# A change to a kernel

A Trainium2 kernel in raw Bass. Each change is traced through the code before it is run; then its result is given, and at the end why.

## The inputs

From the reference program:

~~~python
kernel_name = 'mk_gnn_resnorm_d4_gnn_r64_5759e9'
~~~

The reference program's inputs, by name, type and shape:

~~~text
x: float32 [100000, 32]
src: int32 [25000]
dst: int32 [25000]
edge_attr3_2x32: float32 [25000, 2, 32]
edge_attr_3: float32 [25000, 3]
edge_attr_32: float32 [25000, 32]
edge_weight: float32 [25000]
L0_gnn_w1: float32 [1, 64]
L0_gnn_b1: float32 [64]
L0_gnn_w2: float32 [64, 384]
L0_gnn_b2: float32 [384]
L2_gnn_W1: float32 [96, 64]
L2_gnn_b1: float32 [64]
L2_gnn_W2: float32 [64, 32]
L2_gnn_b2: float32 [32]
L3_gnn_W1: float32 [32, 32]
L3_gnn_b1: float32 [32]
L3_gnn_W2s: float32 [32, 64]
L3_gnn_b2s: float32 [64]
L3_gnn_W2d: float32 [32, 64]
L3_gnn_b2d: float32 [64]
L3_gnn_attn: float32 [1, 2, 32]
~~~

## The kernel

This version passes the check below. Parts that the changes do not touch are left out, as marked.

~~~python
from contextlib import ExitStack
from math import pi, sqrt
import concourse.bass as bass
from concourse import mybir
N_NODES, FEAT = 100000, 32
N_EDGES = 25000
P = 128
T = -(-N_EDGES // P)
E_PAD = P * T
FULL = N_EDGES // T
REST = N_EDGES - FULL * T
LOG_LO = 7
HI = -(-(N_NODES >> LOG_LO) // 16) * 16
PAD_DST, PAD_NEXT = 131071, 131070
SKIP = 1 << 20
HID0, PATHS = 64, 384
HEADS, HF = 2, 64
# ... lines 18 to 29 stand in the diff
MSG = GATHER_CHUNK * FEAT
D_ROWS = 60
D_CHUNKS = N_NODES // (P * D_ROWS)
D_TAIL = N_NODES - D_CHUNKS * P * D_ROWS
TAIL_P, TAIL_ROWS = D_TAIL // 4, 4
NODE_STEPS = 11
N_WEIGHT_LOADS = 20
UNIT_ROWS = 12
D_UNITS = D_ROWS // UNIT_ROWS
def gnn_kernel(nc, x, src, dst, r_feat, rel, edge_attr, edge_weight, w1, b1, w2, b2,
               m_w1, m_b1, m_w2, m_b2, g_w1, g_b1, g_w2s, g_b2s, g_w2d, g_b2d, attn, out):
    f32, i32, f16 = mybir.dt.float32, mybir.dt.int32, mybir.dt.float16
    ALU, ACT, AX = mybir.AluOpType, mybir.ActivationFunctionType, mybir.AxisListType.X
    with ExitStack() as ctx:
        def sb(name, shape, dt=f32):
            return ctx.enter_context(nc.sbuf_tensor(name, shape, dt))
        def sem(name):
            return ctx.enter_context(nc.semaphore(name))
# ... lines 48 to 53 stand in the diff
        A_msg = sb("A_msg", [P, T, FEAT])
        A_sum = sb("A_sum", [P, T, FEAT])
        A_tmp = sb("A_tmp", [P, T, FEAT])
# ... lines 57 to 59 left out
        def carver(of):
            at = [0]
            def carve(parts, *dims, dt=f32):
                n = 1
                for d in dims:
                    n *= d
                words = n if dt in (f32, i32) else n // 2
                view = of[0:parts, at[0]:at[0] + words]
                at[0] += words
                assert at[0] <= of.shape[1]
                if dt is not f32:
                    view = view.bitcast(dt)
                if len(dims) == 2:
                    view = view.rearrange("p (a b) -> p a b", b=dims[1])
                if len(dims) == 3:
                    view = view.rearrange("p (a b c) -> p a b c", b=dims[1], c=dims[2])
                return view
            return carve
        src_i = sb("src_i", [P, T], i32)
        dst_i = sb("dst_i", [P, T], i32)
        nxt_i = sb("nxt_i", [P, T], i32)
        pos_i = sb("pos_i", [P, T], i32)
# ... lines 82 to 86 left out
        same = sb("same", [P, T])
        same_pen = sb("same_pen", [P, T])
        in_first = sb("in_first", [P, T])
        in_first_pen = sb("in_first_pen", [P, T])
        in_final = sb("in_final", [P, T])
        dinv = sb("dinv", [P, T])
        stat = sb("stat", [P, T])
        std = sb("std", [P, T])
# ... lines 95 to 100 stand in the diff
        rows = sb("rows", [32, 8, P])
        diag = sb("diag", [P, P])
# ... lines 103 to 105 left out
        carry = sb("carry", [P, 32])
# ... lines 107 to 123 left out
        banks = [ctx.enter_context(nc.psum_tensor(f"bank_{b}", [P, 512], f32)) for b in range(8)]
        loaded_dst, loaded_src, loaded_edges = sem("loaded_dst"), sem("loaded_src"), sem("loaded_edges")
        loaded_w, pads_ready = sem("loaded_w"), sem("pads_ready")
        pool_seq, consts_ready, dve_seq = sem("pool_seq"), sem("consts_ready"), sem("dve_seq")
        src_rows = [sem(f"src_rows_{c}") for c in range(CHUNKS)]
        dst_rows, pos_rows = sem("dst_rows"), sem("pos_rows")
        var_ready, std_ready = sem("var_ready"), sem("std_ready")
        centered, squared = sem("centered"), sem("squared")
# ... lines 132 to 138 left out
        cw_done, cw_copied = sem("cw_done"), sem("cw_copied")
        pre_ready, pre_turned = sem("pre_ready"), sem("pre_turned")
# ... lines 141 to 152 stand in the diff
        a_act, a_used = sem("a_act"), sem("a_used")
        quad_rows = [[sem(f"quad_rows_{k}_{s}") for s in range(SLOTS)] for k in (3, 4)]
# ... lines 155 to 164 left out
        cv = carver(A_msg[:].rearrange("p t f -> p (t f)"))
        hi_hot = cv(P, HIST_SLOTS * 2, HI, dt=f16)
        cv = carver(A_sum[:].rearrange("p t f -> p (t f)"))
        lo_hot = cv(P, HIST_SLOTS * 4, P, dt=f16)
        lo_far = cv(P, HIST_SLOTS, P, dt=f16)
        cv = carver(work_flat)
# ... lines 171 to 176 left out
        g5 = cv(P, GATHER_CHUNK, 8, 5)
        vec_a = cv(P, GATHER_CHUNK, 24)
# ... lines 179 to 188 stand in the diff
        pos_zero = cv(P, HI)
        pos_int_t = cv(P, 7, P, dt=i32)
# ... lines 191 to 194 left out
        cv = carver(work_flat)
# ... lines 196 to 198 left out
        cv = carver(tmp_flat)
# ... lines 200 to 203 left out
        cv = carver(tmp_flat)
        msgT = cv(P, SLOTS, GATHER_CHUNK * FEAT)
        edge_no = small2[:, 0, :].bitcast(i32)
# ... lines 207 to 215 left out
        def bcast(ap, n):
            return ap.unsqueeze(len(ap.shape)).to_broadcast(list(ap.shape) + [n])
        def mid(ap, n):
            return ap.unsqueeze(1).to_broadcast([ap.shape[0], n, ap.shape[1]])
        main = "(p t) -> p t"
        main3 = "(p t) f -> p t f"
        def pipeline(eng, *steps):
            lag = len(steps) - 1
            def turn(i, parity):
                for k, step in enumerate(steps):
                    if step is None or isinstance(i, int) and not 0 <= i - k < QUADS:
                        continue
                    step(i - k, (parity - k) % SLOTS)
# ... lines 229 to 237 left out
        def in_turn(*steps):
            for i in range(CHUNKS + len(steps) - 1):
# ... lines 240 to 255 stand in the diff
        def node_rows(ap, c, parts):
            if parts == P:
                return ap[bass.ds(c * (P * D_ROWS), P * D_ROWS), :].rearrange("(p r) f -> p r f", p=P)
            return ap[D_CHUNKS * P * D_ROWS:N_NODES, :].rearrange("(p r) f -> p r f", p=parts)
        def node_units(slot, n_rows):
            if n_rows == TAIL_ROWS:
                return [(0, slot, TAIL_ROWS)]
            return [(j, (slot + j) % SLOTS, UNIT_ROWS) for j in range(D_UNITS)]
        block = ctx.enter_context(nc.Block())
        @block.sync
        def _(sp):
            sp.wait_ge(pads_ready, 1)
            for tile, ap, off, done in ((src_i, src, 0, loaded_src), (dst_i, dst, 0, loaded_dst),
                                        (nxt_i, dst, 1, loaded_dst)):
                n = REST - off
                sp.dma_start(tile[0:FULL, :], ap[off:off + FULL * T].rearrange(main, t=T)).then_inc(done, 16)
                sp.dma_start(tile[FULL:FULL + 1, 0:n],
                             ap[off + FULL * T:off + FULL * T + n].rearrange("(p t) -> p t", p=1)).then_inc(done, 16)
            sp.dma_start(ew[0:FULL, 0:T], edge_weight[0:FULL * T].rearrange(main, t=T)).then_inc(loaded_edges, 16)
            sp.dma_start(ew[FULL:FULL + 1, 0:REST],
                         edge_weight[FULL * T:N_EDGES].rearrange("(p t) -> p t", p=1)).then_inc(loaded_edges, 16)
# ... lines 277 to 282 stand in the diff
                (w1rep[:, 0:HID0], w1[0, :].partition_broadcast(P)), (b1col[0:HID0, :], b1.rearrange(col, b=1)),
# ... lines 284 to 292 left out
            ):
                sp.dma_start(to, of).then_inc(loaded_w, 16)
            sp.wait_ge(pos_int, 1)
            table = pos_table.rearrange("(h l) a -> h (l a)", l=P)
# ... lines 297 to 299 left out
            sp.dma_start(table[whole * P:HI, :], pos_int_t[0:HI - whole * P, whole, :]).then_inc(pos_stored, 16)
            def exchange(k, of):
                sp.wait_ge(table_ready, k + 1)
                sp.dma_start(tables[k].rearrange(main3, t=T), of[:]).then_inc(table_stored, 16)
# ... lines 304 to 317 stand in the diff
                sp.wait_ge(a_used, q + 1)
                sp.dma_start(rf[0:FULL, slot], edges[0:FULL * T, :].rearrange("(p t) f -> p t f", t=T)
                             [:, bass.ds(q * 4, 4), :]).then_inc(rf_in[slot], 16)
# ... lines 321 to 335 left out
        def _(pool):
# ... lines 337 to 345 left out
            pool.memset(A_src[:], 0.0).then_inc(pads_ready, 1)
# ... lines 347 to 350 left out
            pool.memset(ident[:], 0.0).then_inc(pool_seq, 1)
# ... lines 352 to 357 stand in the diff
            def gather(column, of, idx, limit, done, columns=range(T)):
                for t in columns:
                    pool.indirect_dma_start(
                        out=column(t), out_offset=None, in_=of,
                        in_offset=bass.IndirectOffsetOnAxis(ap=idx[:, t:t + 1], axis=0),
                        bounds_check=limit, oob_is_err=False).then_inc(done(t), 16)
# ... lines 364 to 382 stand in the diff
                        pool.wait_ge(here, 64 * (q // SLOTS))
                    gather(lambda t: A_src[:, t, :], tables[k], pos_i, E_PAD - 1, lambda t: here,
                           range(4 * q, 4 * q + 4))
            for slot in range(SLOTS):
                pool.wait_ge(n_stored[slot], 16 * (D_CHUNKS // 2 + 1))
            for t in range(T):
                if t % GATHER_CHUNK == 0:
                    pool.wait_ge(final_ready, t // GATHER_CHUNK + 1)
# ... lines 391 to 395 left out
        def _(act):
            done = {"root": 0, "square": 0}
            def next_root(scale, bias=True):
                done["root"] += 1
                act.wait_ge(var_ready, done["root"])
                nc.scalar.activation(std[:], stat[:], ACT.Sqrt, scale=scale,
                                     bias=eps_t[:] if bias else 0.0).then_inc(std_ready, 1)
            def next_square(of):
                done["square"] += 1
                act.wait_ge(centered, done["square"])
# ... lines 406 to 411 stand in the diff
                    slot = k % HIST_SLOTS
# ... lines 413 to 415 left out
                    nc.scalar.activation(far, iota16[:, 0:P], ACT.Abs, bias=minus_lo[:, t]).then_inc(lo_seq, 1)
                    act.wait_ge(lo_seq, i * HIST_UNITS + (k + 1))
                    nc.scalar.activation(lo_hot[:, 4 * slot + 2, :], far, ACT.Relu,
                                         scale=minus_val_hi[:, t], bias=val_hi[:, t])
                    nc.scalar.activation(lo_hot[:, 4 * slot + 3, :], far, ACT.Relu,
                                         scale=minus_val_lo[:, t], bias=val_lo[:, t]).then_inc(lo_ready, 1)
            act.wait_ge(loaded_w, 16 * N_WEIGHT_LOADS)
            act.sem_inc(hid_ready, SLOTS)
            with act.Fori(0, T // 4) as i:
                for slot in range(SLOTS):
# ... lines 426 to 428 left out
                    nc.scalar.activation(hidT[:, slot, :], banks[slot][0:HID0 + 1, 0:2 * P], ACT.Relu,
                                         bias=b1col[:]).then_inc(hid_ready, 1)
# ... lines 431 to 469 stand in the diff
                act.wait_ge(n_stored[slot], 16 * (D_CHUNKS // 2 + 1))
            act.sem_inc(e_catT, SLOTS)
            act.sem_inc(e_hT, SLOTS)
            def bring_src(q, slot):
                act.wait_ge(quad_rows[0][slot], q * 32 + (64 - 32 * slot))
                act.wait_ge(e_turned, q + 1)
                nc.scalar.copy(cat[:, slot, :, 0:32], A_src[:, bass.ds(q * 4, 4), :]).then_inc(e_cat, 1)
# ... lines 477 to 534 left out
        def _(pe):
            def turn(out_ap, in_ap, n):
                return nc.tensor.transpose(out_ap, in_ap, ident[0:n, 0:n])
            seams = {"n": 0}
            def seam(width):
                seams["n"] += 1
                pe.wait_ge(ends_ready, 2 + seams["n"])
                turn(banks[6][0:width, 0:P], end_col[:, 0:width], P).then_inc(ends_turned, 1)
                pe.wait_ge(carry_ready, seams["n"])
                turn(banks[7][:, 0:width], seam_shift[0:width, :], width).then_inc(carry_turned, 1)
            pe.wait_ge(consts_ready, 1)
# ... lines 546 to 551 stand in the diff
            half = HI // 2
# ... lines 553 to 555 left out
            pe.sem_inc(onehots_used, HIST_SLOTS)
# ... lines 557 to 576 left out
            pe.sem_inc(pre_turned, SLOTS)
            pe.sem_inc(radial_ready, SLOTS)
            pe.wait_ge(pos_int, 1)
            def turn_pre(u, slot):
                pe.wait_ge(pre_ready, u + 1)
                pe.wait_ge(hid_ready, u + 1)
                for j in range(2):
                    last = turn(banks[slot][0:HID0 + 1, j * P:(j + 1) * P], pre[:, slot, j, :], P)
# ... lines 585 to 591 stand in the diff
                    pe.wait_ge(radial_used, u + 1)
                    for j in range(2):
                        last = nc.tensor.matmul(banks[2 + 2 * slot + j][:, 0:PATHS], hidT[:, slot, j * P:(j + 1) * P],
                                                w2fold[:], start=True, stop=True)
# ... lines 596 to 603 stand in the diff
                pe.wait_ge(n_loaded[slot], half * 16 + 16)
                for j, s, nr in node_units(slot, n_rows):
                    u = c * D_UNITS + j
                    pe.wait_ge(n_xt, u + 1)
                    for k in range(nr // 4):
                        r = j * UNIT_ROWS + 4 * k
                        last = turn(banks[s][:, k * parts:(k + 1) * parts],
                                    n_x[0:parts, slot, r:r + 4, :].rearrange("p r f -> p (r f)"), parts)
                    last.then_inc(n_turned, 1)
                    pe.wait_ge(n_xt, u + (1 + SLOTS))
                    pe.wait_ge(n_bank, u + 1)
                    for k in range(nr // 4):
                        for w in range(2):
                            last = nc.tensor.matmul(banks[2 + 2 * w + s][0:parts, k * P:(k + 1) * P],
                                                    n_xT[:, s, k * parts:(k + 1) * parts],
                                                    nodes_w[:, w * P:(w + 1) * P], start=True, stop=True)
# ... lines 620 to 626 stand in the diff
            pe.sem_inc(e_v, SLOTS)
# ... lines 628 to 693 left out
        def _(v):
            count = {"seq": 0, "root": 0, "square": 0, "ends": 0, "turned": 0, "carry": 0}
            def step(ins):
                count["seq"] += 1
                ins.then_inc(dve_seq, 1)
                v.wait_ge(dve_seq, count["seq"])
            def done(ins, s, n):
                ins.then_inc(s, 1)
                v.wait_ge(s, n)
            def tt(o, a, b, op):
                return v.tensor_tensor(out=o, in0=a, in1=b, op=op)
            def ts(o, a, s1, op0, s2=None, op1=None):
                if op1 is None:
                    return v.tensor_scalar(o, a, s1, None, op0)
                return v.tensor_scalar(o, a, s1, s2, op0, op1)
            def stt(o, a, s, b, op0, op1):
                return v.scalar_tensor_tensor(out=o, in0=a, scalar=s, in1=b, op0=op0, op1=op1)
            def total(o, a, op=ALU.add):
                return v.tensor_reduce(out=o, in_=a, axis=AX, op=op)
            def root(ins):
                count["root"] += 1
                done(ins, var_ready, count["root"])
                v.wait_ge(std_ready, count["root"])
                step(v.reciprocal(std[:], std[:]))
            def norm(a):
# ... lines 719 to 721 left out
                done(tt(a[:], a[:], bcast(stat[:], FEAT), ALU.add), centered, count["square"])
                v.wait_ge(squared, count["square"])
# ... lines 724 to 730 stand in the diff
                w = slice(0, width)
                flip = slice(None, None, -1) if back else slice(None)
                step(v.tensor_tensor_scan(out=seam_state[w, flip], data0=rows[w, state_row, flip],
                                          data1=banks[6][w, 0:P][:, flip], initial=first, op0=op0, op1=op1))
# ... lines 735 to 737 left out
                if back:
                    ins = tt(seam_shift[w, 0:P - 1], seam_state[w, 1:P], rows[w, carry_row, 0:P - 1], op0)
                else:
                    ins = tt(seam_shift[w, 1:P], seam_state[w, 0:P - 1], rows[w, carry_row, 1:P], op0)
                done(ins, carry_ready, count["carry"])
# ... lines 743 to 754 stand in the diff
                step(scan(to, of, same, ALU.mult, ALU.add, 0.0))
                step(seam(to, of.shape[2], 0, 1, in_first, ALU.mult, ALU.add, 0.0))
# ... lines 757 to 759 left out
            def spread(to, of, tmp):
                step(tt(tmp[:], of[:], bcast(is_last[:], of.shape[2]), ALU.mult))
                step(scan(to, tmp, not_last, ALU.mult, ALU.add, 0.0, back=True))
                step(seam(to, of.shape[2], 4, 5, in_final, ALU.mult, ALU.add, 0.0, back=True))
            v.memset(A_dst[:], 0.0).then_inc(gather_ok, 1)
# ... lines 765 to 780 left out
            for k, e in enumerate((T - 1, 0)):
                count["ends"] += 1
                done(ts(diag[:], ident[:], dst_f[:, e:e + 1], ALU.mult), ends_ready, count["ends"])
                v.wait_ge(ends_turned, count["ends"])
# ... lines 785 to 788 left out
            step(tt(rows[:, 1, 1:P], last_row[:, 0:P - 1], first_row[:, 1:P], ALU.is_equal))
            step(ts(rows[:, 2:4, :], rows[:, 0:2, :], -1.0, ALU.add, BIG, ALU.mult))
# ... lines 791 to 796 stand in the diff
            for to, of in ((0, 1), (1, 2), (2, 0), (3, 1), (4, 2)):
                ins = tt(unit[:, :, to], rel_t[:, :, of], std[:], ALU.mult)
# ... lines 799 to 833 left out
            step(ts(hi_digit, hi_digit, -1.0, ALU.add))
# ... lines 835 to 840 stand in the diff
            step(ts(nxt_i[:], edge_no, LOG_LO, ALU.arith_shift_right))
            ts(val_hi, nxt_i[:], float(P), ALU.mult)
# ... lines 843 to 855 left out
            for h in range(2):
                at, sum_h = slice(h * HI // 2, (h + 1) * HI // 2), banks[6 + h][:, 0:HI // 2]
                step(ts(pos_zero[:, at], sum_h, 0.0, ALU.is_equal, float(SKIP), ALU.mult))
                ins = stt(pos_f[:, at], sum_h, -1.0, pos_zero[:, at], ALU.add, ALU.add)
# ... lines 860 to 863 left out
            done(v.tensor_copy(pos_int_t[0:HI - 6 * P, 6, :], banks[5][0:HI - 6 * P, 2 * P:3 * P]), pos_int, 1)
# ... lines 865 to 870 stand in the diff
            v.sem_inc(prod_used, SLOTS)
            for c in range(CHUNKS):
                v.wait_ge(src_rows[c], 16 * GATHER_CHUNK)
# ... lines 874 to 914 left out
                step(tt(vec_out, beta, a4, ALU.add))
                step(tt(a4, n_at(2), g5[:, :, :, 1:4], ALU.mult))
# ... lines 917 to 958 stand in the diff
                    v.wait_ge(n_std, c * 4 + k)
                    nstep(v.reciprocal(tmp, dev))
                n_in = [0]
                def nstep(ins):
                    n_in[0] += 1
                    ins.then_inc(node_seq, 1)
                    v.wait_ge(node_seq, c * NODE_STEPS + n_in[0])
                v.wait_ge(n_bank, c * D_UNITS + (n_unit + SLOTS))
# ... lines 967 to 976 left out
                done(tt(o, o, mid(gb1c[0:parts], n_rows), ALU.add), n_z, c + 1)
                v.wait_ge(n_zsq, c + 1)
# ... lines 979 to 994 stand in the diff
            for slot in range(SLOTS):
                v.wait_ge(n_stored[slot], 16 * (D_CHUNKS // 2 + 1))
            step(v.memset(hidT2[HID0:HID0 + 1], 1.0))
            v.sem_inc(e_vused, SLOTS)
            def quad(a, q):
                return a[:, bass.ds(q * 4, 4), :]
            def bring_dst(q, slot):
                v.wait_ge(e_turned, q + 1)
                v.tensor_copy(cat[:, slot, :, 32:64], quad(A_sum, q))
                v.tensor_copy(cat[:, slot, :, 64:96], quad(A_tmp, q)).then_inc(e_catd, 1)
# ... lines 1005 to 1092 left out
~~~

## The check

Each version is built for the chip and then run in the instruction-level simulator with its race detector on. The run must end, and the outputs must be finite and agree with the reference within bounds. A version can fail by a data race, a semaphore race, a deadlock, NaN or inf, wrong values, a read of memory that it has not written, or a refusal by the build. The simulator fills memory that was never written with NaN and refuses most reads of bytes that still belong to an earlier tile. The race detector takes semaphore waits and drains, with what follows from them, as order. Queue order serves between TensorE's matmuls and transposes, except in the row-tile case below; on another engine it does not order a compute instruction's write after an earlier compute instruction's read, whatever the distance. It also counts as data races, when nothing orders them, two engines on one PSUM bank and 32-partition quadrant, reads included; two matmuls from different row tiles of one tiling mode into one bank and quadrant; and two Pool instructions in which different Q7 cores both read or both write the same 16 partitions, the cores being counted from each operand's start partition. A wait on an engine's compute instruction covers its earlier compute instructions. Most reads of SBUF or PSUM bytes last written under another tensor's name are refused, padding included.

## Change 1, to the kernel above

~~~diff
--- before.py
+++ after.py
@@ -18,12 +18,15 @@
 EPS = 1e-5
 BIG = 1e38
 NEG_SLOPE = 0.2
+FEW = 64
+TOP = -(-T // 8) * 8
 SLOTS = 2
 Y0, C1 = 0.5 / sqrt(pi), sqrt(3 / (4 * pi))
 K1, K2 = C1 / sqrt(6), sqrt(3 / (8 * pi))
 NORM0, NORM1 = sqrt(4 * pi) / sqrt(16), sqrt(4 * pi) * sqrt(3) / sqrt(32)
 GATHER_CHUNK = 28
 CHUNKS = T // GATHER_CHUNK
+SHORT_AFTER = 5
 HIST_UNITS = GATHER_CHUNK // 2
 HIST_SLOTS = HIST_UNITS // 2
 QUADS = T // 4
@@ -48,6 +51,8 @@
         def dram(name, shape, dt=f32):
             return nc.dram_tensor(name, shape, dt).ap()
         pos_table = dram("pos_table", (HI * P, 1), i32)
+        short_rows = dram("short_rows", (E_PAD, 1), i32)
+        edge_sums = dram("edge_sums", (E_PAD, FEAT))
         tables = [dram(f"table_{k}", (E_PAD, FEAT)) for k in range(5)]
         A_dst = sb("A_dst", [P, T, FEAT])
         A_src = sb("A_src", [P, T, FEAT])
@@ -95,6 +100,12 @@
         r3 = sb("r3", [P, T])
         small = sb("small", [P, 4, T])
         small2 = sb("small2", [P, 4, T])
+        idx_short = nxt_i
+        idx_next = sb("idx_next", [P, T], i32)
+        out_short = sb("out_short", [P, T], i32)
+        same_short, in_first_short, dinv_short = small[:, 1, :], small[:, 2, :], small[:, 3, :]
+        n_short = sb("n_short", [1, 1], i32)
+        row_base = sb("row_base", [P, 1])
         ident = sb("ident", [P, P])
         ones = sb("ones", [P, 32])
         eps_t = sb("eps_t", [P, 1])
@@ -141,12 +152,16 @@
         hid_ready, radial_ready, radial_used = sem("hid_ready"), sem("radial_ready"), sem("radial_used")
         table_ready, table_stored, rows_in = sem("table_ready"), sem("table_stored"), sem("rows_in")
         gather_ok = sem("gather_ok")
+        zeros_stored, count_ready, count_turned = sem("zeros_stored"), sem("count_ready"), sem("count_turned")
+        short_ready, short_stored = sem("short_ready"), sem("short_stored")
+        few_done, rest_done, short_in = sem("few_done"), sem("rest_done"), sem("short_in")
+        acc_ready, sums_in = sem("acc_ready"), sem("sums_in")
         n_loaded = [sem(f"n_loaded_{s}") for s in range(SLOTS)]
         n_turned, n_xt, n_mm = sem("n_turned"), sem("n_xt"), sem("n_mm")
         n_bank = sem("n_bank")
         n_var, n_std, n_z, n_zsq, n_out = sem("n_var"), sem("n_std"), sem("n_z"), sem("n_zsq"), sem("n_out")
         n_stored = [sem(f"n_stored_{s}") for s in range(SLOTS)]
-        ea_in, tmp_free = sem("ea_in"), sem("tmp_free")
+        ea_in = sem("ea_in")
         e_cat, e_catd, e_turned, e_catT = sem("e_cat"), sem("e_catd"), sem("e_turned"), sem("e_catT")
         e_h, e_hT, e_v, e_vused = sem("e_h"), sem("e_hT"), sem("e_v"), sem("e_vused")
         a_cat, a_turned, a_catT, a_mm = sem("a_cat"), sem("a_turned"), sem("a_catT"), sem("a_mm")
@@ -179,10 +194,15 @@
         cv = carver(work_flat)
         n_x = cv(P, SLOTS, D_ROWS, FEAT)
         n_o = cv(P, SLOTS, D_ROWS, FEAT)
-        n_q = cv(P, D_ROWS, FEAT)
-        n_xT = cv(P, SLOTS, 3 * P)
-        n_s = cv(P, 4, D_ROWS)
+        n_q = cv(P, SLOTS, D_ROWS, FEAT)
+        n_s = cv(P, SLOTS * 4, D_ROWS)
+        n_xT = small2[:].rearrange("p a t -> p (a t)")[:, 0:SLOTS * 3 * P].rearrange("p (s w) -> p s w", s=SLOTS)
+        cv = carver(A_sum[:].rearrange("p t f -> p (t f)"))
+        keys, top, top_i = cv(P, 3, T), cv(P, 3, TOP), cv(P, 3, TOP, dt=i32)
+        kept, run, before, run_end, spare = cv(P, T), cv(P, T), cv(P, T), cv(P, T), cv(P, TOP)
+        flag, short_row_i = cv(P, TOP), cv(P, T, dt=i32)
         cv = carver(tmp_flat)
+        deg, left = cv(P, T), cv(P, T)
         unit = cv(P, T, 5)
         w2raw = cv(HID0 + 1, PATHS)
         pos_f = cv(P, HI)
@@ -240,16 +260,17 @@
                 for k, step in enumerate(steps):
                     if 0 <= i - k < CHUNKS:
                         step(i - k)
-        NODE_PAIRS = [(0, 2, False), (2, 4, False), (4, D_CHUNKS // 2, True)]
+        NODE_PAIRS = [(0, 2, False), (2, 4, False), (4, 6, False), (6, D_CHUNKS // 2, True)]
         assert D_CHUNKS % 2 == 1 and D_UNITS % 2 == 1
         def node_chunks(eng, body, first, last, tail):
             if first == 0:
                 body(0, 0, 0, P, D_ROWS)
                 body(1, 0, 1, P, D_ROWS)
                 first = 1
-            with eng.Fori(first, last) as i:
-                body(i * 2, i, 0, P, D_ROWS)
-                body(i * 2 + 1, i, 1, P, D_ROWS)
+            if last > first:
+                with eng.Fori(first, last) as i:
+                    body(i * 2, i, 0, P, D_ROWS)
+                    body(i * 2 + 1, i, 1, P, D_ROWS)
             if tail:
                 body(D_CHUNKS - 1, D_CHUNKS // 2, 0, P, D_ROWS)
                 body(D_CHUNKS, D_CHUNKS // 2, 1, TAIL_P, TAIL_ROWS)
@@ -277,6 +298,8 @@
             sp.dma_start(rel_t[0:FULL], rel[0:FULL * T, :].rearrange(main3, t=T)).then_inc(loaded_edges, 16)
             sp.dma_start(rel_t[FULL:FULL + 1, 0:REST],
                          rel[FULL * T:N_EDGES, :].rearrange("(p t) f -> p t f", p=1)).then_inc(loaded_edges, 16)
+            sp.wait_ge(gather_ok, 1)
+            sp.dma_start(edge_sums.rearrange(main3, t=T), A_dst[:]).then_inc(zeros_stored, 16)
             row, col = "(a b) -> a b", "(a b) -> a b"
             for to, of in (
                 (w2raw[0:HID0, :], w2), (w2raw[HID0:HID0 + 1, :], b2.rearrange(row, a=1)),
@@ -304,14 +327,26 @@
             def load_nodes(c, half, slot, parts, n_rows):
                 sp.wait_ge(n_turned, c * D_UNITS + D_UNITS)
                 sp.dma_start(n_x[0:parts, slot, 0:n_rows, :], node_rows(x, c, parts)).then_inc(n_loaded[slot], 16)
-            for k, (first, last, tail) in enumerate(NODE_PAIRS):
-                exchange(k, A_tmp)
-                node_chunks(sp, load_nodes, first, last, tail)
-            exchange(3, A_dst)
-            sp.wait_ge(tmp_free, 1)
+            sp.wait_ge(short_ready, 1)
+            sp.dma_start(short_rows.rearrange("(p t) a -> p (t a)", t=T), short_row_i).then_inc(short_stored, 16)
+            n = sp.value_load(n_short[0:1, 0:1], min_val=0, max_val=T)
+            exchange(0, A_tmp)
+            node_chunks(sp, load_nodes, *NODE_PAIRS[0])
+            for k in (1, 2):
+                sp.wait_ge(table_ready, k + 1)
+                table = tables[k].rearrange(main3, t=T)
+                with sp.If(n > FEW):
+                    sp.dma_start(table, A_sum[:]).then_inc(table_stored, 16)
+                with sp.Else():
+                    sp.dma_start(table[:, 0:FEW, :], A_sum[:, 0:FEW, :]).then_inc(table_stored, 16)
+                node_chunks(sp, load_nodes, *NODE_PAIRS[k])
+            node_chunks(sp, load_nodes, *NODE_PAIRS[3])
+            sp.wait_ge(short_in, 5)
+            sp.dma_start(A_msg[:], edge_sums.rearrange(main3, t=T)).then_inc(sums_in, 16)
             sp.dma_start(A_tmp[0:FULL], edge_attr[0:FULL * T, :].rearrange(main3, t=T)).then_inc(ea_in, 16)
             sp.dma_start(A_tmp[FULL:FULL + 1, 0:REST, :],
                          edge_attr[FULL * T:N_EDGES, :].rearrange("(p t) f -> p t f", p=1)).then_inc(ea_in, 16)
+            exchange(3, A_dst)
             exchange(4, A_dst)
             edges = r_feat.rearrange("e h f -> e (h f)")
             def load_rf(q, slot, rest_row):
@@ -352,6 +387,7 @@
             pool.wait_ge(pool_seq, 1)
             pool.affine_select(out=ident[:], in_=ident[:], compare_op=ALU.not_equal, fill=1.0, base=0,
                                pattern=[[-1, P]], channel_multiplier=1)
+            pool.iota(left, pattern=[[-1, T]], base=T, channel_multiplier=0, allow_small_or_imprecise_dtypes=True)
             pool.iota(edge_no, pattern=[[1, T]], base=1, channel_multiplier=T)
             pool.iota(iota16, pattern=[[1, HI]], base=0, channel_multiplier=0,
                       allow_small_or_imprecise_dtypes=True).then_inc(consts_ready, 1)
@@ -364,19 +400,42 @@
             pool.wait_ge(loaded_src, 32)
             pool.wait_ge(pads_ready, 1)
             gather(lambda t: A_src[:, t, :], x, src_i, N_NODES - 1, lambda t: src_rows[t // GATHER_CHUNK])
-            pool.wait_ge(loaded_dst, 64)
-            pool.wait_ge(gather_ok, 1)
-            gather(lambda t: A_dst[:, t, :], x, dst_i, N_NODES - 1, lambda t: dst_rows)
             pool.wait_ge(pos_stored, 32)
             gather(lambda t: pos_i[:, t:t + 1], pos_table, src_i, N_NODES - 1, lambda t: pos_rows)
-            pool.wait_ge(pos_rows, 16 * T)
-            for k in range(5):
+            pool.wait_ge(loaded_dst, 64)
+            pool.wait_ge(zeros_stored, 16)
+            gather(lambda t: A_dst[:, t, :], x, dst_i, N_NODES - 1, lambda t: dst_rows)
+            pool.wait_ge(short_ready, 1)
+            n = pool.value_load(n_short[0:1, 0:1], min_val=0, max_val=T)
+            turns = [0]
+            def short_columns(move):
+                turns[0] += 1
+                for t in range(FEW):
+                    move(t).then_inc(few_done, 16)
+                with pool.If(n > FEW):
+                    for t in range(FEW, T):
+                        move(t).then_inc(rest_done, 16)
+                    pool.wait_ge(rest_done, 16 * (T - FEW) * turns[0])
+                pool.wait_ge(few_done, 16 * FEW * turns[0])
+                pool.sem_inc(short_in, 1)
+            def take_short(column, of, idx):
+                return lambda t: pool.indirect_dma_start(
+                    out=column(t), out_offset=None, in_=of,
+                    in_offset=bass.IndirectOffsetOnAxis(ap=idx[:, t:t + 1], axis=0),
+                    bounds_check=E_PAD - 1, oob_is_err=False)
+            pool.wait_ge(short_stored, 16)
+            short_columns(take_short(lambda t: idx_next[:, t:t + 1], short_rows, idx_short))
+            for k in range(3):
                 pool.wait_ge(table_stored, 16 * (k + 1))
                 pool.wait_ge(gather_ok, k + 2)
-                if k < 3:
-                    gather(lambda t: A_msg[:, t, :], tables[k], pos_i, E_PAD - 1, lambda t: rows_in)
-                    pool.wait_ge(rows_in, 16 * T * (k + 1))
-                    continue
+                short_columns(take_short(lambda t: A_msg[:, t, :], tables[k], idx_next if k else idx_short))
+            pool.wait_ge(acc_ready, 1)
+            short_columns(lambda t: pool.indirect_dma_start(
+                out=edge_sums, out_offset=bass.IndirectOffsetOnAxis(ap=out_short[:, t:t + 1], axis=0),
+                in_=A_tmp[:, t, :], in_offset=None, bounds_check=E_PAD - 1, oob_is_err=False))
+            for k in (3, 4):
+                pool.wait_ge(table_stored, 16 * (k + 1))
+                pool.wait_ge(gather_ok, k + 2)
                 for q in range(QUADS):
                     here = quad_rows[k - 3][q % SLOTS]
                     if q >= SLOTS:
@@ -406,6 +465,7 @@
                 nc.scalar.activation(A_sum[:], of[:], ACT.Square).then_inc(squared, 1)
             act.wait_ge(consts_ready, 1)
             next_root(1.0, bias=False)
+            next_root(1.0, bias=False)
             act.wait_ge(digits_ready, 1)
             with act.Fori(0, T // GATHER_CHUNK) as i:
                 for k in range(HIST_UNITS):
@@ -431,39 +491,59 @@
             next_square(A_dst)
             next_root(1.0 / FEAT)
             next_root(1.0, bias=False)
+            act.sem_inc(n_xt, SLOTS)
+            act.sem_inc(n_bank, SLOTS)
+            def node_unit(c, j, s, nr):
+                slot = c % SLOTS
+                parts = P if c < D_CHUNKS else TAIL_P
+                u, n, width = c * D_UNITS + j, nr * FEAT, (nr // 4) * parts
+                act.wait_ge(n_turned, u + (1 + SLOTS * D_UNITS))
+                act.wait_ge(n_mm, u + 1)
+                nc.scalar.copy(n_xT[:, s, 0:width], banks[s][:, 0:width]).then_inc(n_xt, 1)
+                act.wait_ge(n_mm, u + (1 + SLOTS))
+                r = j * UNIT_ROWS
+                nc.scalar.activation(n_q[0:parts, slot, r:r + nr, :].rearrange("p r f -> p (r f)"),
+                                     banks[2 + s][0:parts, 0:n], ACT.Square)
+                if j == 0 and c >= SLOTS:
+                    act.wait_ge(n_stored[slot], c // SLOTS * 16)
+                nc.scalar.copy(n_o[0:parts, slot, r:r + nr, :].rearrange("p r f -> p (r f)"),
+                               banks[4 + s][0:parts, 0:n]).then_inc(n_bank, 1)
+            def node_norms(c):
+                slot = c % SLOTS
+                parts, n_rows = (P, D_ROWS) if c < D_CHUNKS else (TAIL_P, TAIL_ROWS)
+                var, dev = n_s[0:parts, 4 * slot, 0:n_rows], n_s[0:parts, 4 * slot + 1, 0:n_rows]
+                def node_root(k, scale):
+                    act.wait_ge(n_var, c * 4 + k)
+                    nc.scalar.activation(dev, var, ACT.Sqrt, scale=scale, bias=eps_t[0:parts]).then_inc(n_std, 1)
+                def node_square():
+                    act.wait_ge(n_z, c + 1)
+                    nc.scalar.activation(n_q[0:parts, slot, 0:n_rows, :], n_o[0:parts, slot, 0:n_rows, :],
+                                         ACT.Square).then_inc(n_zsq, 1)
+                def node_store():
+                    node_root(4, 1.0 / FEAT)
+                    act.wait_ge(n_out, c + 1)
+                    act.dma_start(node_rows(out, c, parts), n_o[0:parts, slot, 0:n_rows, :]).then_inc(n_stored[slot], 16)
+                return [lambda: node_root(1, 1.0 / FEAT), lambda: node_root(2, 1.5625),
+                        lambda: node_root(3, 4.0), node_square, node_store]
+            def nodes(first, last_pair, tail):
+                chunks = list(range(2 * first, 2 * last_pair)) + ([D_CHUNKS - 1, D_CHUNKS] if tail else [])
+                norms = []
+                for c in chunks:
+                    units = node_units(c % SLOTS, D_ROWS if c < D_CHUNKS else TAIL_ROWS)
+                    for j in range(D_UNITS):
+                        if j < len(units):
+                            node_unit(c, *units[j])
+                        if norms:
+                            norms[j]()
+                    norms = node_norms(c)
+                for part in norms:
+                    part()
+            for window in NODE_PAIRS:
+                nodes(*window)
             next_square(A_src)
             next_root(1.0 / FEAT)
             next_root(1.5625)
             next_root(4.0)
-            act.sem_inc(n_xt, SLOTS)
-            act.sem_inc(n_bank, SLOTS)
-            def nodes(c, half, slot, parts, n_rows):
-                if not isinstance(half, int) or half:
-                    act.wait_ge(n_stored[slot], half * 16)
-                for j, s, nr in node_units(slot, n_rows):
-                    u, n, width = c * D_UNITS + j, nr * FEAT, (nr // 4) * parts
-                    act.wait_ge(n_turned, u + (1 + SLOTS * D_UNITS))
-                    act.wait_ge(n_mm, u + 1)
-                    nc.scalar.copy(n_xT[:, s, 0:width], banks[s][:, 0:width]).then_inc(n_xt, 1)
-                    act.wait_ge(n_mm, u + (1 + SLOTS))
-                    r = j * UNIT_ROWS
-                    nc.scalar.activation(n_q[0:parts, r:r + nr, :].rearrange("p r f -> p (r f)"),
-                                         banks[2 + s][0:parts, 0:n], ACT.Square)
-                    nc.scalar.copy(n_o[0:parts, slot, r:r + nr, :].rearrange("p r f -> p (r f)"),
-                                   banks[4 + s][0:parts, 0:n]).then_inc(n_bank, 1)
-                var, dev = n_s[0:parts, 0, 0:n_rows], n_s[0:parts, 1, 0:n_rows]
-                for k, scale in enumerate((1.0 / FEAT, 1.5625, 4.0)):
-                    act.wait_ge(n_var, c * 4 + (k + 1))
-                    nc.scalar.activation(dev, var, ACT.Sqrt, scale=scale, bias=eps_t[0:parts]).then_inc(n_std, 1)
-                act.wait_ge(n_z, c + 1)
-                nc.scalar.activation(n_q[0:parts, 0:n_rows, :], n_o[0:parts, slot, 0:n_rows, :],
-                                     ACT.Square).then_inc(n_zsq, 1)
-                act.wait_ge(n_var, c * 4 + 4)
-                nc.scalar.activation(dev, var, ACT.Sqrt, scale=1.0 / FEAT, bias=eps_t[0:parts]).then_inc(n_std, 1)
-                act.wait_ge(n_out, c + 1)
-                act.dma_start(node_rows(out, c, parts), n_o[0:parts, slot, 0:n_rows, :]).then_inc(n_stored[slot], 16)
-            for first, last, tail in NODE_PAIRS:
-                node_chunks(act, nodes, first, last, tail)
             next_square(A_dst)
             next_root(1.0 / FEAT)
             for slot in range(SLOTS):
@@ -546,6 +626,8 @@
             for k in range(2):
                 pe.wait_ge(ends_ready, k + 1)
                 nc.tensor.matmul(banks[6 + k][0:32, 0:P], ones[:], diag[:], start=True, stop=True).then_inc(ends_turned, 1)
+            seam(1)
+            seam(1)
             for k in range(2):
                 pe.wait_ge(weights_folded, k + 1)
                 nc.tensor.matmul(banks[4 + k][:, 0:P], nodes_t[:], nodes_w[:, 0:P], start=True, stop=True).then_inc(cw_done, 1)
@@ -585,7 +667,7 @@
                 last.then_inc(pre_turned, 1)
             turn_pre(0, 0)
             turn_pre(1, 1)
-            with pe.Fori(0, T // 4) as i:
+            def radial_pair(i):
                 for slot in range(SLOTS):
                     u = i * 2 + slot
                     pe.wait_ge(hid_ready, u + (1 + SLOTS))
@@ -596,8 +678,13 @@
                     last.then_inc(radial_ready, 1)
                 for slot in range(SLOTS):
                     turn_pre(i * 2 + (2 + slot), slot)
+            with pe.Fori(0, SHORT_AFTER * GATHER_CHUNK // 4) as i:
+                radial_pair(i)
+            pe.wait_ge(count_ready, 1)
+            turn(banks[6][0:1, 0:P], spare[:, 0:1], P).then_inc(count_turned, 1)
+            with pe.Fori(SHORT_AFTER * GATHER_CHUNK // 4, QUADS) as i:
+                radial_pair(i)
             seam(32)
-            seam(1)
             pe.sem_inc(n_mm, SLOTS)
             pe.sem_inc(n_turned, SLOTS * D_UNITS)
             def nodes(c, half, slot, parts, n_rows):
@@ -620,7 +707,8 @@
                     last.then_inc(n_mm, 1)
             for first, last_pair, tail in NODE_PAIRS:
                 node_chunks(pe, nodes, first, last_pair, tail)
-                seam(32)
+                if not tail:
+                    seam(32)
             seam(32)
             pe.sem_inc(e_turned, SLOTS)
             pe.sem_inc(e_h, SLOTS)
@@ -724,7 +812,7 @@
                 root(total(stat[:], A_sum[:]))
                 return tt(a[:], a[:], bcast(std[:], FEAT), ALU.mult)
             def seam(to, width, state_row, carry_row, mask, op0, op1, first, back=False):
-                e = 0 if back else T - 1
+                e = 0 if back else to.shape[1] - 1
                 count["ends"] += 1
                 done(v.tensor_copy(end_col[:, 0:width], to[:, e, :]), ends_ready, count["ends"])
                 v.wait_ge(ends_turned, count["ends"])
@@ -743,12 +831,12 @@
                 v.wait_ge(carry_turned, count["carry"])
                 step(v.tensor_copy(carry[:, w], banks[7][:, w]))
                 for f in range(width):
-                    last = stt(to[:, :, f], mask[:], carry[:, f:f + 1], to[:, :, f], op0, op1)
+                    last = stt(to[:, :, f], mask[:, 0:to.shape[1]], carry[:, f:f + 1], to[:, :, f], op0, op1)
                 return last
             def scan(to, of, mask, op0, op1, first, back=False):
                 flip = slice(None, None, -1) if back else slice(None)
                 for f in range(of.shape[2]):
-                    last = v.tensor_tensor_scan(out=to[:, flip, f], data0=mask[:, flip], data1=of[:, flip, f],
+                    last = v.tensor_tensor_scan(out=to[:, flip, f], data0=mask[:, 0:of.shape[1]][:, flip], data1=of[:, flip, f],
                                                 initial=first, op0=op0, op1=op1)
                 return last
             def sums(to, of):
@@ -791,6 +879,12 @@
             step(tt(rows[:, 5, 0:P - 1], last_row[:, 0:P - 1], first_row[:, 1:P], ALU.is_equal))
             step(tt(rows[:, 4, :], last_row, first_row, ALU.is_equal))
             step(tt(rows[:, 4, :], rows[:, 4, :], rows[:, 5, :], ALU.mult))
+            a1, b1_, c1_ = (a[:].unsqueeze(2) for a in (r3, stat, dinv))
+            step(v.memset(dinv[:], 1.0))
+            sums(a1, c1_)
+            spread(b1_, a1, c1_)
+            root(v.tensor_copy(deg, stat[:]))
+            step(v.tensor_copy(dinv[:], std[:]))
             v.wait_ge(loaded_edges, 64)
             step(tt(rel_sq, rel_t, rel_t, ALU.mult))
             root(total(stat[:], rel_sq))
@@ -835,6 +929,7 @@
             step(ts(nxt_i[:], dst_i[:], P - 1, ALU.bitwise_and))
             v.tensor_copy(lo_digit, nxt_i[:])
             step(ts(minus_lo, nxt_i[:], -1.0, ALU.mult))
+            step(ts(row_base[:], edge_no[:, 0:1], -1.0, ALU.add))
             step(ts(nxt_i[:], edge_no, P - 1, ALU.bitwise_and))
             v.tensor_copy(val_lo, nxt_i[:])
             step(ts(minus_val_lo, nxt_i[:], -1.0, ALU.mult))
@@ -865,6 +960,83 @@
             def prepare(u_next, slot, t):
                 v.wait_ge(pre_turned, u_next + 1)
                 tt(pre[:, slot], mid(w1rep[:], 2), bcast(ew[:, bass.ds(t, 2)], HID0 + 1), ALU.mult).then_inc(pre_ready, 1)
+            def scan1(to, of, mask, back=False):
+                flip = slice(None, None, -1) if back else slice(None)
+                return v.tensor_tensor_scan(out=to[:, flip], data0=mask[:, flip], data1=of[:, flip], initial=0.0,
+                                            op0=ALU.mult, op1=ALU.add)
+            def make_short():
+                v.wait_ge(pos_rows, 16 * T)
+                step(v.tensor_copy(spare[:, 0:T], pos_i[:]))
+                step(ts(kept, spare[:, 0:T], SKIP / 2, ALU.is_lt))
+                v.memset(kept[:, 0:1], 1.0)
+                step(v.memset(kept[:, T - 1:T], 1.0))
+                key = [keys[:, k, :] for k in range(3)]
+                ts(key[0], left, 32768.0, ALU.mult, 32767.0, ALU.add)
+                step(ts(spare[:, 0:T], spare[:, 0:T], 32767.0, ALU.min))
+                step(tt(key[0], key[0], spare[:, 0:T], ALU.subtract))
+                step(scan1(run, kept, same))
+                step(ts(flag[:, 0:T], run, 1.0, ALU.is_equal))
+                step(ts(key[1], deg, 2.0, ALU.mult))
+                step(tt(key[1], key[1], flag[:, 0:T], ALU.add))
+                step(stt(key[1], left, 65536.0, key[1], ALU.mult, ALU.add))
+                step(v.memset(before[:, T - 1:T], 0.0))
+                step(v.tensor_copy(before[:, 0:T - 1], same[:, 1:T]))
+                step(ts(flag[:, 0:T], before, -1.0, ALU.mult, 1.0, ALU.add))
+                step(ts(spare[:, 0:T], left, -1.0, ALU.mult, float(T), ALU.add))
+                step(tt(flag[:, 0:T], flag[:, 0:T], spare[:, 0:T], ALU.mult))
+                step(scan1(run_end, flag[:, 0:T], before, back=True))
+                step(stt(key[2], left, 256.0, run_end, ALU.mult, ALU.add))
+                step(tt(keys, keys, mid(kept, 3), ALU.mult))
+                step(v.memset(before, 1.0))
+                step(scan1(spare[:, 0:T], kept, before))
+                step(ts(spare[:, 0:T], spare[:, 0:T], row_base[:], ALU.add, float(-1 - SKIP), ALU.add))
+                step(ts(flag[:, 0:T], run, 0.0, ALU.is_gt))
+                step(tt(spare[:, 0:T], spare[:, 0:T], flag[:, 0:T], ALU.mult))
+                step(ts(short_row_i, spare[:, 0:T], float(SKIP), ALU.add))
+                done(total(spare[:, 0:1], kept), count_ready, 1)
+                v.wait_ge(count_turned, 1)
+                step(total(spare[0:1, 8:9], banks[6][0:1, 0:P], ALU.max))
+                step(v.tensor_copy(n_short[:], spare[0:1, 8:9]))
+                n = v.value_load(n_short[0:1, 0:1], min_val=0, max_val=T)
+                step(v.memset(top, 0.0))
+                def take_top(r):
+                    at = slice(8 * r, 8 * r + 8)
+                    for k in range(3):
+                        ins = v.max(out=top[:, k, at], in_=key[k])
+                    step(ins)
+                    for k in range(3):
+                        ins = v.match_replace(out=key[k], in_to_replace=top[:, k, at], in_values=key[k], imm_value=0.0)
+                    step(ins)
+                for r in range(FEW // 8):
+                    take_top(r)
+                at = count["seq"]
+                with v.If(n > FEW):
+                    for r in range(FEW // 8, TOP // 8):
+                        take_top(r)
+                with v.Else():
+                    v.sem_inc(dve_seq, count["seq"] - at)
+                step(v.tensor_copy(top_i, top))
+                own = slice(0, T)
+                step(ts(keys[:, 0, :].bitcast(i32), top_i[:, 0, own], 32767, ALU.bitwise_and))
+                ts(idx_short[:], keys[:, 0, :].bitcast(i32), -1.0, ALU.mult, 32767.0, ALU.add)
+                step(ts(spare.bitcast(i32), top_i[:, 1, :], 1, ALU.bitwise_and))
+                step(v.tensor_copy(flag, spare.bitcast(i32)))
+                ts(same_short[:], flag[:, own], -1.0, ALU.mult, 1.0, ALU.add)
+                step(scan1(run, flag[:, own], before))
+                ts(in_first_short[:], run, 1.0, ALU.is_equal)
+                step(ts(keys[:, 0, :].bitcast(i32), top_i[:, 1, own], 1, ALU.arith_shift_right))
+                step(ts(keys[:, 0, :].bitcast(i32), keys[:, 0, :].bitcast(i32), 32767, ALU.bitwise_and))
+                step(ts(dinv_short[:], keys[:, 0, :].bitcast(i32), 1.0, ALU.max))
+                step(ts(kept, top[:, 2, own], 0.0, ALU.is_equal))
+                step(v.memset(run_end, 1.0))
+                step(tt(run_end[:, 0:T - 1], flag[:, 1:T], kept[:, 1:T], ALU.max))
+                step(ts(kept, kept, -1.0, ALU.mult, 1.0, ALU.add))
+                step(tt(run_end, run_end, kept, ALU.mult))
+                step(ts(keys[:, 0, :].bitcast(i32), top_i[:, 2, own], 255, ALU.bitwise_and))
+                step(ts(run, keys[:, 0, :].bitcast(i32), row_base[:], ALU.add, float(-SKIP), ALU.add))
+                step(tt(run, run, run_end, ALU.mult))
+                step(ts(out_short[:], run, float(SKIP), ALU.add))
+                done(v.memset(idx_next[:], SKIP), short_ready, 1)
             prepare(0, 0, 0)
             prepare(1, 1, 2)
             v.sem_inc(radial_used, SLOTS)
@@ -917,42 +1089,23 @@
                 step(tt(vec_out, vec_out, a4, ALU.subtract))
                 step(tt(a4, n_at(0), bcast(path_sums[:, :, 8:16], 3), ALU.mult))
                 step(tt(vec_out, vec_out, a4, ALU.add))
+                if c == SHORT_AFTER - 1:
+                    make_short()
             sums(A_sum, A_msg)
             v.wait_ge(dst_rows, 16 * T)
             step(tt(A_dst[:], A_dst[:], A_sum[:], ALU.add))
             step(norm(A_dst))
-            deg = stat[:].unsqueeze(2)
-            step(v.memset(small[:, 0, :], 1.0))
-            step(scan(deg, small[:, 0, :].unsqueeze(2), same, ALU.mult, ALU.add, 0.0))
-            root(seam(deg, 1, 0, 1, in_first, ALU.mult, ALU.add, 0.0))
-            step(v.tensor_copy(dinv[:], std[:]))
             v.wait_ge(pos_stored, 32)
             done(tt(A_tmp[:], A_dst[:], bcast(dinv[:], FEAT), ALU.mult), table_ready, 1)
             v.memset(A_msg[:], 0.0).then_inc(gather_ok, 1)
             step(ts(A_dst[:], A_dst[:], 1.25, ALU.mult))
-            step(total(stat[:], A_src[:]))
-            step(ts(stat[:], stat[:], -1.0 / FEAT, ALU.mult))
-            count["square"] += 1
-            done(tt(A_src[:], A_src[:], bcast(stat[:], FEAT), ALU.add), centered, count["square"])
-            v.wait_ge(squared, count["square"])
-            root(total(stat[:], A_sum[:]))
-            r1 = small[:, 0, :]
-            step(v.tensor_copy(r1, std[:]))
-            step(tt(stat[:], stat[:], std[:], ALU.mult))
-            root(stt(stat[:], stat[:], 1.0 / FEAT, std[:], ALU.mult, ALU.mult))
-            step(ts(std[:], std[:], 1.25, ALU.mult))
-            step(tt(r1, r1, std[:], ALU.mult))
-            step(tt(stat[:], stat[:], std[:], ALU.mult))
-            root(tt(stat[:], stat[:], std[:], ALU.mult))
-            step(ts(r3[:], std[:], 2.0, ALU.mult))
-            step(tt(A_src[:], A_src[:], bcast(r1, FEAT), ALU.mult))
-            dinv_sq = std
-            step(tt(dinv_sq[:], dinv[:], dinv[:], ALU.mult))
+            root(ts(stat[:], dinv_short[:], 1.0, ALU.mult))
+            step(v.tensor_copy(dinv_short[:], std[:]))
             def nodes(c, half, slot, parts, n_rows):
                 n_unit = len(node_units(slot, n_rows))
                 def s(k):
-                    return n_s[0:parts, k, 0:n_rows]
-                o, q = n_o[0:parts, slot, 0:n_rows, :], n_q[0:parts, 0:n_rows, :]
+                    return n_s[0:parts, 4 * slot + k, 0:n_rows]
+                o, q = n_o[0:parts, slot, 0:n_rows, :], n_q[0:parts, slot, 0:n_rows, :]
                 var, dev, r, tmp = s(0), s(1), s(2), s(3)
                 def nroot(k, ins):
                     done(ins, n_var, c * 4 + k)
@@ -979,16 +1132,49 @@
                 nroot(4, total(var, q))
                 assert n_in[0] == NODE_STEPS
                 done(tt(o, o, bcast(tmp, FEAT), ALU.mult), n_out, c + 1)
-            for k, (first, last_pair, tail) in enumerate(NODE_PAIRS):
-                node_chunks(v, nodes, first, last_pair, tail)
-                v.wait_ge(rows_in, 16 * T * (k + 1))
-                done(scan(A_sum, A_msg, same, ALU.mult, ALU.add, 0.0), gather_ok, k + 3)
-                step(seam(A_sum, FEAT, 0, 1, in_first, ALU.mult, ALU.add, 0.0))
+            n = v.value_load(n_short[0:1, 0:1], min_val=0, max_val=T)
+            def propagate(k, width):
+                a_sum, a_msg, acc = A_sum[:, 0:width, :], A_msg[:, 0:width, :], A_tmp[:, 0:width, :]
+                by = bcast(dinv_short[:, 0:width], FEAT)
+                step(scan(a_sum, a_msg, same_short, ALU.mult, ALU.add, 0.0))
                 if k < 2:
-                    done(tt(A_tmp[:], A_sum[:], bcast(dinv_sq[:], FEAT), ALU.mult), table_ready, k + 2)
-                step(tt(A_sum[:], A_sum[:], bcast(dinv[:], FEAT), ALU.mult))
-                step(stt(A_dst[:], A_sum[:], 0.25, A_dst[:], ALU.mult, ALU.add))
-            v.sem_inc(tmp_free, 1)
+                    v.memset(a_msg, 0.0).then_inc(gather_ok, 1)
+                step(seam(a_sum, FEAT, 0, 1, in_first_short, ALU.mult, ALU.add, 0.0))
+                step(tt(a_sum, a_sum, by, ALU.mult))
+                ins = tt(acc, acc, a_sum, ALU.add) if k else v.tensor_copy(acc, a_sum)
+                if k < 2:
+                    step(ins)
+                    done(tt(a_sum, a_sum, by, ALU.mult), table_ready, k + 2)
+                else:
+                    done(ins, acc_ready, 1)
+            for k in range(3):
+                node_chunks(v, nodes, *NODE_PAIRS[k])
+                v.wait_ge(short_in, k + 2)
+                before_it = dict(count)
+                with v.If(n > FEW):
+                    propagate(k, T)
+                count.update(before_it)
+                with v.Else():
+                    propagate(k, FEW)
+            node_chunks(v, nodes, *NODE_PAIRS[3])
+            step(total(stat[:], A_src[:]))
+            step(ts(stat[:], stat[:], -1.0 / FEAT, ALU.mult))
+            count["square"] += 1
+            done(tt(A_src[:], A_src[:], bcast(stat[:], FEAT), ALU.add), centered, count["square"])
+            v.wait_ge(squared, count["square"])
+            root(total(stat[:], A_sum[:]))
+            r1 = small[:, 0, :]
+            step(v.tensor_copy(r1, std[:]))
+            step(tt(stat[:], stat[:], std[:], ALU.mult))
+            root(stt(stat[:], stat[:], 1.0 / FEAT, std[:], ALU.mult, ALU.mult))
+            step(ts(std[:], std[:], 1.25, ALU.mult))
+            step(tt(r1, r1, std[:], ALU.mult))
+            step(tt(stat[:], stat[:], std[:], ALU.mult))
+            root(tt(stat[:], stat[:], std[:], ALU.mult))
+            step(ts(r3[:], std[:], 2.0, ALU.mult))
+            done(tt(A_src[:], A_src[:], bcast(r1, FEAT), ALU.mult), gather_ok, 5)
+            v.wait_ge(sums_in, 16)
+            step(stt(A_dst[:], A_msg[:], 0.25, A_dst[:], ALU.mult, ALU.add))
             done(norm(A_dst), table_ready, 4)
             spread(A_sum, A_dst, A_msg)
             v.wait_ge(ea_in, 32)
~~~

### Trace

1. The diff, hunk by hunk.
- Constants: FEW = 64, TOP = 200, SHORT_AFTER = 5, with T = 196, CHUNKS = 7, QUADS = 49.
- DRAM: `short_rows`, `edge_sums`. SBUF: `idx_next`, `out_short`, `n_short`, `row_base`; `idx_short` aliases `nxt_i`; `same_short`, `in_first_short`, `dinv_short` are rows 1 to 3 of `small`.
- Semaphores: nine new ones; `tmp_free` goes.
- Carving: `n_q` and `n_s` gain slots, `n_xT` moves to `small2`; `keys` to `short_row_i` are carved from A_sum; `deg`, `left` from A_tmp.
- NODE_PAIRS becomes four windows, the fourth (6, 6, tail).
- SP: stores zeros to `edge_sums`, stores `short_row_i`, exchanges shortened tables, loads `edge_sums` into A_msg.
- Pool: `left` iota, reordered gathers, short gathers, one scatter.
- ACT: one extra root, interleaved node units and norms, norm of A_src moved.
- PE: two `seam(1)` early, radial loop split at 35, a count transpose into bank 6.
- DVE: degree computed early, `make_short` after chunk 4, `propagate` under If/Else.

2. Do the early seams and the extra root pair up? DVE runs `sums(a1, c1_)` and `spread(b1_, a1, c1_)`, one width-1 seam each, then one `root`. PE adds two `seam(1)`, ACT one `next_root(1.0, bias=False)`. The late `seam(1)` and degree root are gone, but that place still has a root for `dinv_short`, which ACT's remaining `next_root(1.0, bias=False)` serves. Counts agree.

3. Can the split radial loop stall? 35 trips cover units 0 to 69, the columns of chunks 0 to 4. Trip 34 ends with `turn_pre` of units 70 and 71. Those need `pre_ready`, raised by `prepare`; its calls inside the chunk loop are left out. Their look-ahead appears to be two units, as the two calls before the loop suggest, so PE reaches `pe.wait_ge(count_ready, 1)`, and DVE raises it inside `make_short`. Bank 6 is outside banks 0 to 5 used by the radial stage, and DVE waits `count_turned` before reading it.

4. Do the packed keys stay exact? Key 0 peaks at 196·32768 + 32767 = 6,455,295, key 1 at about 196·65536 = 12.8 million plus twice a degree, both below 2^24 = 16,777,216. A degree up to 25000 doubles to 50000, below 65536. Key 2 peaks near 196·256 + 255. The decode inverts key 0 by `32767` minus the low bits. A missing position becomes 32767, above E_PAD - 1 = 25087, and is skipped by the bounds check. Arithmetic is sound here.

5. Does the shortened selection balance `dve_seq`? The If body runs r = 8 to 24, 17 rounds of two steps, 34 increments. The Else does `v.sem_inc(dve_seq, count["seq"] - at)`, also 34. In `propagate` the counts are restored before Else and both arms call the same number of steps, so the PE seams see the same `ends_ready`.

6. Space in A_sum: 588 + 600 + 600 + 784 + 200 + 200 + 196 = 3168 words of 6272. `short_row_i` sits at words 2972 to 3167, columns t of about 92 to 98. The histogram's `lo_hot` shares A_sum; `v.wait_ge(pos_rows, 16 * T)` comes after that histogram's table was stored, so the first writes of `make_short` are ordered.

7. Who reads `short_row_i`, and who writes those bytes next? DVE writes it with `step(ts(short_row_i, ...))`, then raises `short_ready` at the end. SP waits `short_ready` and issues `sp.dma_start(short_rows.rearrange(...), short_row_i).then_inc(short_stored, 16)`. The only printed wait on `short_stored` is Pool's `pool.wait_ge(short_stored, 16)`.

After `make_short` DVE runs chunks 5 and 6, then `sums(A_sum, A_msg)`, whose first act is `step(scan(to, of, same, ...))`. That loops f = 0 to 31 and writes `to[:, :, f]`, all 6272 words, including 2972 to 3167.

8. Does any other wait order that scan behind the DMA's read? `short_stored` is a new name and a diff prints every changed line, so the left-out lines of the chunk loop cannot mention it. They wait on things whose producers must themselves follow the store. `src_rows[5]`, `src_rows[6]` come from Pool gathers issued before Pool waits `short_ready`. PE in the radial loop waits on `hid_ready`, `pre_ready`, `radial_used`, `count_ready`, none from SP. ACT's hidden layer waited on `loaded_w`, an earlier SP load. `dst_rows` is waited after the scan, and its gathers precede Pool's `short_stored` wait.

The DVE waits that follow the store, `v.wait_ge(short_in, k + 2)` in the propagation among them, come after the scan has overwritten A_sum. The Trainium skill's DMA page says a completion semaphore is the order available, and an issued DMA is not a finished one. Two chunks of elapsed time are no order. The read of `short_row_i` and the scan's writes are therefore unordered: a write after an unwaited DMA read.

9. The other A_sum handover: table k+1 is stored by SP from A_sum; DVE's next scan waits `short_in`, which follows Pool's `table_stored` wait. That reuse closes, and so does A_tmp, read by exchange 0 and first rewritten in `propagate(0, ...)` after `short_in` reaches 2.

10. The zeros: SP waits `gather_ok` 1, reads A_dst; Pool waits `zeros_stored` 16 before gathering into A_dst. Ordered.

11. The tail: `short_in` reaches 1 + 3 + 1 = 5, so SP's wait of 5 ends after the scatter; A_msg is loaded after `acc_ready`, hence after the last scan of A_msg. `gather_ok` runs 1, 2, 3, 4, then 5 from A_src. No cycle appears.

12. ACT's interleaving: the store of chunk c - 2 is issued before chunk c waits `n_stored` at j = 0, within a window during chunk c - 1 at j = 4. The tail chunk has one unit but the loop still runs five norm parts. It advances.

13. Weighing: the one fault found is the unordered pair on A_sum, SP's store of `short_row_i` against DVE's full scan in `sums(A_sum, A_msg)`. It exists on every run, since it depends on missing waits and not on data, and the detector should report it. Values would probably still be right, as the store is short and two chunks intervene. Forecast: a data race.

Verdict before the run: it fails with a data race (chance of passing: 12 in 100).

### Result

The version failed with a data race.

~~~text
RaceCondition: Single-core race (core 0)
WRITE(A_sum) without proper synchronization with prior op READ(A_sum) that updates short_stored to 16, but this WRITE only waited on short_stored >= 0. The prior op is SDMA packets on HWDGE queue of SP (qSPDynamicHW) engines 0,1,2,3,4,5,6,7,8,9,10,11,12,13,14,15 (#33 on engine 0).
Prior Instruction I-89 :  SP DMACopy wait:S[short_ready]>=1 out=[dt.int32@short_rows_set:[[196, 128], [1, 196]]] in=[dt.int32@A_sum_set+2972:[[6272, 128], [1, 196]]] queue=qSPDynamicHW mode=Copy oob_is_err=True cce_op=AluOpType.bypass single_packet=False ant_dge_precooked=True  update:S[short_stored]+=16
Current Instruction I-12008 : DVE TensorScalarPtr wait:S[dve_seq]>=219 out=[dt.float32@A_sum_set:[[6272, 128], [32, 196]]] in=[dt.float32@same_set:[[196, 128], [1, 196]], 0, dt.float32@A_msg_set:[[6272, 128], [32, 196]]] op0=AluOpType.mult reverse0=False op1=AluOpType.add reverse1=False apply_transpose=False is_tensor_scalar_addr=False is_scalar_tensor_tensor=True is_tensor_tensor_scan=True negate_second_output=False 
~~~

## Trying a fix

Steps 7 and 8 found it. I-89 is SP's store reading words 2972 to 3167 of A_sum; I-12008 is the first column's scan in sums(A_sum, A_msg), holding short_stored >= 0. DVE needs that store's full count of 16 before the scan.

~~~diff
--- before.py
+++ after.py
@@ -1092,4 +1092,5 @@
                 if c == SHORT_AFTER - 1:
                     make_short()
+            v.wait_ge(short_stored, 16)
             sums(A_sum, A_msg)
             v.wait_ge(dst_rows, 16 * T)
~~~

The new wait puts all of the scan's writes, and ACT's later squares into A_sum, behind the finished read. The semaphore gets one increment of 16, and SP issues that store after short_ready, before it waits for table_ready, so no cycle forms. The handovers of A_sum and A_tmp in step 9, and SP's load into A_msg in step 11, close through short_in. What remains is a hidden second fault in the long changed tail, in the If/Else arms or in left-out users of small and small2. Chance of passing: 77 in 100.

The patched version passed the check.

The run confirms that the wait closes the reported pair and that no second fault stops the check; the patched version was not run on a chip. The patch cures the fault and keeps the whole change. It gives up only the freedom to start the scan while the store is unfinished. A wait placed in `make_short` after `short_ready` would also cure it, but would hold back the two chunks that still overlap the store.

## Why change 1 failed

The deciding rule is in the message, and the Trainium skill's DMA page agrees: the completion semaphore at its full count is the ordering an author has. Before the change the printed lines took the exchanged tables from A_tmp and A_dst, so no printed DMA read A_sum there.

On a chip nothing holds the scan back either. A late read would put float sums into `short_rows` and spoil the indices that Pool gathers. Two chunks of work make that unlikely, but do not order it; not run.

The trace in hindsight. The forecast was right. Steps 7 and 8 decided it, and their finding holds. One sentence of step 8 is false as written: "They wait on things whose producers must themselves follow the store." The producers of the waits that step 8 then lists, `short_in` apart, do not follow the completed store, and `short_in` is waited only after the scan, so none of those waits helps here.

Another slip, in step 1: "nine new ones". The added lines name ten semaphores: `zeros_stored`, `count_ready`, `count_turned`, `short_ready`, `short_stored`, `few_done`, `rest_done`, `short_in`, `acc_ready`, `sums_in`.

Step 3 rested on left-out lines for the `prepare` look-ahead. The patched version, with the same radial split, supports its claim that PE reaches the count. Step 13's "Values would probably still be right" is a guess that no run shows.

To carry over. When scratch is carved from a buffer, a DMA from SP reads that scratch, and a compute instruction of a later stage writes any of the same bytes, check that the overwriting engine itself waits for that DMA's completion, directly or through another wait that follows from it.
